# A change to a kernel

A Trainium2 kernel in raw Bass. Each change is traced through the code before it is run; then its result is given, and at the end why.

## The inputs

From the reference program:

~~~python
kernel_name = 'mk_flamingo_gated_d2_seqx_r4_42fb79'
~~~

The reference program's inputs, by name, type and shape:

~~~text
x: float32 [32, 128, 256]
ctx_1024: float32 [32, 128, 256]
fside_BxS2_0: float32 [32, 128]
g_xattn: float32 [2]
g_ffn: float32 [2]
L0_xattn_w_q: float32 [256, 256]
L0_xattn_b_q: float32 [256]
L0_xattn_w_k: float32 [256, 256]
L0_xattn_b_k: float32 [256]
L0_xattn_w_v: float32 [256, 256]
L0_xattn_b_v: float32 [256]
L0_xattn_w_o: float32 [256, 256]
L0_xattn_b_o: float32 [256]
L0_ffn_gamma: float32 [256]
L0_ffn_beta: float32 [256]
L0_ffn_Wg: float32 [8, 256]
L0_ffn_bg: float32 [8]
L0_ffn_W1: float32 [8, 1024, 256]
L0_ffn_b1: float32 [8, 1024]
L0_ffn_W2: float32 [8, 256, 1024]
L0_ffn_b2: float32 [8, 256]
L1_xattn_Wq: float32 [256, 256]
L1_xattn_Wk: float32 [256, 256]
L1_xattn_Wv: float32 [256, 256]
L1_xattn_Wo: float32 [256, 256]
L1_ffn_slot_query: float32 [1, 16, 256]
L1_ffn_d_Wq: float32 [256, 256]
L1_ffn_d_Wk: float32 [256, 256]
L1_ffn_d_Wv: float32 [256, 256]
L1_ffn_d_Wo: float32 [256, 256]
L1_ffn_d_bq: float32 [256]
L1_ffn_d_bk: float32 [256]
L1_ffn_d_bv: float32 [256]
L1_ffn_d_bo: float32 [256]
L1_ffn_c_Wq: float32 [256, 256]
L1_ffn_c_Wk: float32 [256, 256]
L1_ffn_c_Wv: float32 [256, 256]
L1_ffn_c_Wo: float32 [256, 256]
L1_ffn_c_bq: float32 [256]
L1_ffn_c_bk: float32 [256]
L1_ffn_c_bv: float32 [256]
L1_ffn_c_bo: float32 [256]
L1_ffn_e_ln_g: float32 [16, 256]
L1_ffn_e_ln_b: float32 [16, 256]
L1_ffn_e_W1: float32 [16, 256, 1024]
L1_ffn_e_b1: float32 [16, 1024]
L1_ffn_e_Wg: float32 [16, 256, 1024]
L1_ffn_e_bg: float32 [16, 1024]
L1_ffn_e_W2: float32 [16, 1024, 256]
L1_ffn_e_b2: float32 [16, 256]
~~~

## The kernel

This version passes the check below. Parts that the changes do not touch are left out, as marked.

~~~python
import itertools
from contextlib import ExitStack
import numpy as np
import concourse.bass as bass
from concourse import mybir
ALU = mybir.AluOpType
ACT = mybir.ActivationFunctionType
AX = mybir.AxisListType.X
F32 = mybir.dt.float32
I32 = mybir.dt.int32
U32 = mybir.dt.uint32
F32R = mybir.dt.float32r
BF16 = mybir.dt.bfloat16
P = 128
B, D, H = 32, 256, 16
DH = D // H
C = D // P
HC = H // C
G = 4
E0, F0 = 8, 1024
E1, F1, NS = 16, 1024, 16
PAIRS, SINGLES = B + 1, 6
UNITS = PAIRS + SINGLES
WROW = E0 + 4 * 1024
SETS = 6
EARLY_SETS = 4
STASH = 5
EARLY_PAIRS = 6
TOKENS = B * P
ROWS_EACH = TOKENS
SPARE = SINGLES + 2
DUMP = E0 * ROWS_EACH
ARENA = 33776
EPS = 1e-5
QSCALE = 0.25
# ... lines 36 to 43 stand in the diff
    def at(self, item, step):
        if isinstance(item, int):
            item = min(item, self.items - 1)
        return item * len(self.steps) + (self.steps.index(step) + 1 + self.base)
def build(nc, a, out):
    ctx = ExitStack()
    with ctx:
        def sb(name, shape, dt=F32):
            return ctx.enter_context(nc.sbuf_tensor(name, shape, dt))
        def sem(name):
            return ctx.enter_context(nc.semaphore(name))
        def track(name, steps, items=B, base=0):
            return Track(sem(name), steps.split(), items, base)
        x_all = sb("x_all", [P, B + 1, D])
        w_at = nc.sbuf_base
        w_sb = sb("w_sb", [P, len(WEIGHTS), C, D])
        row_sb = sb("row_sb", [P, len(ROWS), D])
        col_sb = sb("col_sb", [P, len(COLS), C])
# ... lines 62 to 93 left out
        cv = {}
        at = 0
# ... lines 96 to 99 left out
        row = {n: row_sb[:, i] for i, n in enumerate(ROWS)}
        col = {n: col_sb[:, i] for i, n in enumerate(COLS)}
# ... lines 102 to 114 left out
        xT = carve(C, P)
# ... lines 116 to 145 left out
        both = rounded("both_r", place[0], E0)
# ... lines 147 to 215 left out
        oT_all = carve(C, NS, B)
        fifth = place[0]
        yg = carve(2, 2, D)
        dVb = carve(2, D)
# ... lines 220 to 222 left out
        mk = carve(C, 2, NS)
# ... lines 224 to 237 left out
        oT2 = carve(C, NS, B)
        kT = carve(C, NS, B)
# ... lines 240 to 251 left out
        stash_ctx = [ctxT[:, 0], ctxT[:, 1], *(xh[:, n, :].rearrange("p (c t) -> p c t", c=C) for n in range(2)), xT]
# ... lines 253 to 269 left out
        slotT = dead[:, 2 * C * D:2 * C * D + C * NS].rearrange("p (c s) -> p c s", c=C)
        sqT = dead[:, 2 * C * D + C * NS:2 * C * D + 2 * C * NS].rearrange("p (c s) -> p c s", c=C)
        qbd = dead[:, 2 * C * D + 2 * C * NS:2 * C * D + 2 * C * NS + C * P].rearrange("p (c h s) -> p c h s", c=C, h=HC)
# ... lines 273 to 275 left out
        v2 = dead[:, 16 * P:32 * P].rearrange("p (c e s b) -> p c e s b", c=C, e=2, s=NS)
# ... lines 277 to 279 left out
        ckb = carve(2, 2, C, HC, NS)
# ... lines 281 to 289 left out
        ps = [psS[:, 0, :], psS[:, 1, :], psT[:, 0, :], psT[:, 1, :]]
# ... lines 291 to 299 left out
        def before(eng, s, value):
            if not isinstance(value, int) or value > 0:
                eng.wait_ge(s, value)
# ... lines 303 to 312 left out
        def valid(i):
            return not isinstance(i, int) or 0 <= i < B
# ... lines 315 to 348 left out
        def tables(dve):
            dve.wait_ge(ld_const, 16 * 5)
            nc.vector.tensor_copy(next_row[:, :], cv["first"])
            nc.vector.tensor_tensor(bvm[:, :, :], col["cbv"][:, :, None].to_broadcast([P, C, 2]),
                                    cv["parity"][:, None, :].to_broadcast([P, C, 2]), ALU.mult)
            nc.vector.tensor_scalar(nbeta[:, :], col["beta"], -1.0, None, ALU.mult)
            for n, name in ((1, "dbq"), (2, "cbq")):
                nc.vector.tensor_scalar(qcol[:, n, :], col[name], QSCALE, None, ALU.mult)
            for c in range(C):
                nc.vector.tensor_scalar(xn_columns[:, C + c, :], ones[:, :], col["beta"][:, c:c + 1], None, ALU.mult)
                last = nc.vector.tensor_scalar(xn_columns[:, c, :], ones[:, :], col["bv0"][:, c:c + 1], None, ALU.mult)
# ... lines 360 to 364 left out
        def folded_rows(dve):
            dve.wait_ge(setup_p, 1)
            nc.vector.tensor_tensor(row["bo0"], ps[7][:, 0:D], row["bo0"], ALU.add).then_inc(setup_v, 1)
            nc.vector.tensor_tensor(bg_sb[:, :], ps[7][:, D:D + E0], bg_sb[:, :], ALU.add).then_inc(setup_v, 1)
            for c in range(C):
                nc.vector.tensor_scalar(wg_sb[:, c, :], wg_sb[:, c, :], col["gamma"][:, c:c + 1], None, ALU.mult)
            dve.wait_ge(setup_a, 1)
            nc.vector.tensor_scalar(row["cbo"], row["cbo"], tg[:, 3:4], None, ALU.mult)
            dve.wait_ge(setup_v, 5)
            nc.vector.tensor_scalar(row["bo0"], row["bo0"], tg[:, 0:1], None, ALU.mult).then_inc(setup_v, 1)
        def attention(L):
# ... lines 376 to 379 left out
            kv_p = track(n + "kv_p", "K V", B if A else B - STASH)
            pre_p = track(n + "pre_p", "xT Q")
# ... lines 382 to 384 left out
            av_p = track(n + "av_p", "av")
            o_p = track(n + "o_p", "avT aT O")
            kv_a = track(n + "kv_a", "K V")
            pre_a = track(n + "pre_a", "xT Q")
            ex_a = track(n + "ex_a", "a b")
            m_a = track(n + "m_a", "mT")
            av_a = track(n + "av_a", "av aT")
            ln_v = track(n + "ln_v", "stats mean xh")
            mx_v = track(n + "mx_v", "h0 h1 hi rest mid lo")
            out_v = track(n + "out_v", "den att x")
            ln_g = track(n + "ln_g", "var rstd")
            if A:
                rt_p = track(n + "rt_p", "xnT lg")
                rk_p = track(n + "rk_p", "rank")
                rk_v = track(n + "rk_v", "oh both pos run ohp slot put")
                rt_a = track(n + "rt_a", "xnT")
                rt_v = track(n + "rt_v", "lg top idx keep")
                bias_g = track(n + "bias_g", "x")
                n2_v = track(n + "n2_v", "stats mean rv xn grow shift res")
                n2_g = track(n + "n2_g", "rstd")
            else:
                ld_y = [sem(n + "ld_y0"), sem(n + "ld_y1")]
                mix_v = track(n + "mix_v", "y0 y1")
# ... lines 408 to 415 stand in the diff
                st_x = [sem(n + "st_x0"), sem(n + "st_x1")]
                end_g = track(n + "end_g", "x")
                x1_g = track(n + "x1_g", "hi lo")
                a1_last.update(ctx=ld_ctx, v=x2_v, o=out_v, m=m_a, s=s_p)
            steps = range(-2, B + 4 if A else B + 5)
            if A:
                a0_last.update(ctx=ld_ctx)
            early = 1 if A else 3
            early_bank = (6, 7, 3)
            parts = ("v0",) if A else ("o1", "v1", "dv")
            ctx_first = 3 if A else early + STASH
            aT_v = Track(rest_v, ["lo"], B)
            ctx_g = Track(rest_g, ["hi", "lo"], B, -2 * ctx_first if A else 2 * (B - 3) - 2 * ctx_first)
            c_hi, c_lo = ctx0 if A else (ctx_hi, ctx_lo)
            def stashed(i):
                return not A and early <= i < early + STASH
            def kv(i):
                return i if A or i < early else i - STASH
            def ctx_of(i):
                return ctxT[:, i % 2] if A or i != 2 else ctx_more
            def sync(sp):
                for k in steps:
                    if A and k == B - 1:
                        sp.wait_ge(kv_p.sem, kv_p.at(B - 1, "V"))
# ... lines 440 to 463 left out
                    if valid(k + 3) and k + 3 >= (2 if A else early + STASH):
                        i = k + 3
                        if A or i >= early + STASH + 2:
                            sp.wait_ge(kv_p.sem, kv_p.at(kv(k + 1), "V"))
                        else:
                            sp.wait_ge(kv_p.sem, kv_p.at(early - 1, "V"))
                        sp.dma_start(ctxT[:, i % 2].rearrange("p c t -> p (c t)"), a["ctxT"][i]).then_inc(ld_ctx[i % 2], 16)
                    if A and valid(k):
                        before(sp, zeroed[k % 2], dma_at(k - 2, k % 2) if k >= 2 else 0)
                        sp.dma_start(xs_dram[0:DUMP, :].rearrange("(e r) d -> r e d", e=E0)[k * P:(k + 1) * P],
                                     zero[:, None, :].to_broadcast([P, E0, D])).then_inc(zeroed[k % 2], 16)
# ... lines 475 to 477 left out
            def tensor(pe):
                def scores(k, h):
                    if valid(k):
# ... lines 481 to 486 left out
                        if not A:
                            for b in range(2):
                                p = slice(32 * (2 * h + b), 32 * (2 * h + b) + 32)
                                nc.tensor.matmul(psS[:, b, :], mine[p, k % 8:k % 8 + 1].to_broadcast([32, P]),
                                                 fs3[p, k // 8, None, :].to_broadcast([32, 4, P]),
# ... lines 492 to 571 left out
                for k in steps:
# ... lines 573 to 578 left out
                    if valid(k - 2):
                        pe.wait_ge(av_a.sem, av_a.at(k - 2, "av"))
# ... lines 581 to 588 left out
                        values(k + 1, 6)
                    if A and k == B + 2:
                        ahead_keys(0)
                    if A and valid(k - 4):
                        pe.wait_ge(rk_v.sem, rk_v.at(k - 4, "both"))
                        before(pe, av_a.sem, av_a.at(k - 2, "av"))
                        for n_, m in enumerate((before_r[:, :], both_rows[:, :])):
                            last = nc.tensor.matmul(ps[4][:, n_ * E0:(n_ + 1) * E0], m, both[:, :], start=True, stop=True)
                        last.then_inc(rk_p.sem, 1)
                    if not A and valid(k - 4):
                        pe.wait_ge(n4_v.sem, n4_v.at(k - 4, "xh"))
                        before(pe, av_a.sem, av_a.at(k - 2, "av"))
                        for c in range(C):
                            last = nc.tensor.transpose(ps[4][:, c * P:(c + 1) * P], xc[:, c * P:(c + 1) * P], cv["ident"])
                        last.then_inc(x1_p.sem, 1)
                    if valid(k + 1):
                        pe.wait_ge(ln_v.sem, ln_v.at(k + 1, "xh"))
                        before(pe, pre_a.sem, pre_a.at(k, "xT"))
# ... lines 607 to 613 stand in the diff
                                                       cv["ident"])
                        last.then_inc(pre_p.sem, 1)
                    if not A and valid(k - 2):
                        pe.wait_ge(out_v.sem, out_v.at(k - 2, "att"))
                        for c in range(C):
                            last = nc.tensor.transpose(ps[7][:, c * P:(c + 1) * P],
                                                       att[:, c * HC:(c + 1) * HC, :].rearrange("p h d -> p (h d)"), cv["ident"])
                        last.then_inc(o_p.sem, 1)
                    if A and k == B + 2:
                        ahead_values(0)
                    if A and valid(k - 3):
                        pe.wait_ge(n2_v.sem, n2_v.at(k - 3, "xn"))
                        before(pe, av_a.sem, av_a.at(k - 2, "av"))
                        before(pe, rk_v.sem, rk_v.at(k - 4, "run") if valid(k - 4) else 0)
                        for c in range(C):
                            last = nc.tensor.transpose(ps[4][:, c * P:(c + 1) * P], xn[:, (k - 3) % 3, c * P:(c + 1) * P],
                                                       cv["ident"])
                        last.then_inc(rt_p.sem, 1)
                    scores(k, 1)
                    if A and valid(k - 2):
                        pe.wait_ge(out_v.sem, out_v.at(k - 2, "att"))
                        for c in range(C):
                            last = nc.tensor.transpose(ps[7][:, c * P:(c + 1) * P],
                                                       att[:, c * HC:(c + 1) * HC, :].rearrange("p h d -> p (h d)"), cv["ident"])
                        last.then_inc(o_p.sem, 1)
                    if not A and valid(k - 4):
                        pe.wait_ge(x1_a.sem, x1_a.at(k - 4, "xT"))
                        for m in range(C):
                            for c in range(C):
                                last = nc.tensor.matmul(ps[4][:, m * P:(m + 1) * P], qa[:, c, m * P:(m + 1) * P],
                                                        x_all[:, k - 4, c * P:(c + 1) * P], start=c == 0, stop=c == C - 1)
# ... lines 645 to 650 stand in the diff
                        last.then_inc(x2_p.sem, 1)
                    if valid(k + 1):
                        pe.wait_ge(pre_a.sem, pre_a.at(k + 1, "xT"))
                        if A and k == -1:
                            pe.wait_ge(ld_q, 16)
                        for m in range(C):
                            for c in range(C):
                                last = nc.tensor.matmul(ps[6][:, m * P:(m + 1) * P], wq[:, c, m * P:(m + 1) * P],
                                                        xT[:, c, :], start=c == 0, stop=c == C - 1)
                        last.then_inc(pre_p.sem, 1)
                    if A and valid(k - 3):
                        pe.wait_ge(rt_a.sem, rt_a.at(k - 3, "xnT"))
                        before(pe, rt_v.sem, rt_v.at(k - 4, "lg") if valid(k - 4) else 0)
                        for c in range(C):
                            last = nc.tensor.matmul(ps[5][:, D:D + E0], xnT[:, c, :], wg_sb[:, c, :],
                                                    start=c == 0, stop=c == C - 1)
                        last.then_inc(rt_p.sem, 1)
                    if valid(k - 2):
                        pe.wait_ge(av_a.sem, av_a.at(k - 2, "aT"))
                        if A:
                            for c in range(C):
                                last = nc.tensor.matmul(ps[7][:, D:2 * D], aT[:, c, :], wo[:, c, :],
                                                        start=c == 0, stop=c == C - 1)
                        else:
                            if k == 2:
                                pe.wait_ge(lo_g.sem, lo_g.at(0, "o1"))
                            pe.wait_ge(aT_v.sem, aT_v.at(k - 2, "lo"))
                            last = thrice(ps[7][:, D:2 * D], (aT_hi, aT_lo), split["o1"])
                        last.then_inc(o_p.sem, 1)
                    if not A and valid(k - 4):
                        before(pe, kv_a.sem, kv_a.at(k + 1, "V"))
                        before(pe, x2_a.sem, x2_a.at(k - 5, "pT"))
                        if k == 4:
                            pe.wait_ge(lo_g.sem, lo_g.at(0, "dv"))
                        pe.wait_ge(x1_g.sem, x1_g.at(k - 4, "lo"))
# ... lines 686 to 692 stand in the diff
                                last = nc.tensor.matmul(ps[5][32 * q:32 * q + 32, m * 2 * NS:(m + 1) * 2 * NS],
                                                        dVb[:, (k - 5) % 2, two], pnT[:, m, 32 * q:32 * q + 32],
                                                        start=True, stop=True)
                        last.then_inc(x2_p.sem, 1)
                    if valid(k):
                        pe.wait_ge(mx_v.sem, mx_v.at(k, "lo"))
                        before(pe, pre_a.sem, pre_a.at(k + 1, "Q"))
                        nc.tensor.matmul(ps[6][:, 0:P], m2[:, :, :, :].rearrange("p g e j -> p (g e j)"), ident_b[:, :],
                                         start=True, stop=True).then_inc(m_p.sem, 1)
                    if valid(k - 1):
                        pe.wait_ge(ex_a.sem, ex_a.at(k - 1, "b"))
                        pe.wait_ge(kv_a.sem, kv_a.at(k - 1, "V"))
                        before(pe, av_a.sem, av_a.at(k - 2, "av"))
                        if A:
                            before(pe, rt_a.sem, rt_a.at(k - 3, "xnT"))
                            before(pe, rk_v.sem, rk_v.at(k - 4, "run") if valid(k - 4) else 0)
                        else:
                            before(pe, x1_v.sem, x1_v.at(k - 4, "s1"))
# ... lines 711 to 718 left out
                    if A and k == B + 2:
                        pe.wait_ge(ld_prep, 48)
                        for m in range(C):
                            for c in range(C):
                                last = nc.tensor.matmul(ps[7][:, m * NS:(m + 1) * NS], prep_w[:, 0, c, m * P:(m + 1) * P],
# ... lines 724 to 727 left out
                    if A and k == B + 3:
# ... lines 729 to 735 left out
                        for m in range(C):
                            last = nc.tensor.matmul(ps[7][:, m:m + 1], qbd[:, m, :, :].rearrange("p h s -> p (h s)"),
                                                    col["dbk"][:, m:m + 1], start=True, stop=True)
# ... lines 739 to 742 left out
            def scalar(act):
                def keys(i, bank):
                    for par in range(2):
                        if A:
                            for c in range(C):
                                last = nc.scalar.activation(kbd[:, i % 3, c, par, :], ps[bank][:, c * P:(c + 1) * P],
                                                            ACT.Identity, bias=bkm[:, c, par:par + 1],
                                                            scale=cv["parity"][:, par:par + 1])
                        else:
                            last = nc.scalar.activation(kbd[:, i % 3, :, par, :],
                                                        ps[bank][:, 0:D].rearrange("p (c t) -> p c t", c=C), ACT.Identity,
                                                        bias=0.0, scale=cv["parity"][:, par:par + 1])
                    last.then_inc(kv_a.sem, 1)
                def values(i, bank):
                    nc.scalar.copy(vz[:, i % 3, :, 0, :], ps[bank][:, D:2 * D].rearrange("p (h d) -> p h d", h=H))\
                        .then_inc(kv_a.sem, 1)
                def stashed_keys(i):
                    for par in range(2):
                        last = nc.scalar.activation(kbd[:, i % 3, :, par, :],
                                                    stash[i - early][:, 0:D].rearrange("p (c t) -> p c t", c=C), ACT.Identity,
                                                    bias=0.0, scale=cv["parity"][:, par:par + 1])
                    last.then_inc(kv_a.sem, 1)
                def stashed_values(i):
                    nc.scalar.copy(vz[:, i % 3, :, 0, :], stash[i - early][:, D:2 * D].rearrange("p (h d) -> p h d", h=H))\
                        .then_inc(kv_a.sem, 1)
                def put_away(n):
                    act.wait_ge(stash_p, n + 1)
                    nc.scalar.copy(stash[n], ps[stash_bank[n]][:, :]).then_inc(stash_a, 1)
# ... lines 771 to 776 left out
                else:
                    nc.scalar.activation(table[:, :], ones[:, 0:1], ACT.Exp)
                    for i in range(early):
                        act.wait_ge(kv_p.sem, kv_p.at(i, "V"))
                        keys(i, early_bank[i])
                        values(i, early_bank[i])
                    for name in parts:
                        nc.scalar.copy(split[name][0][:, :, :], w[name]).then_inc(hi_a.sem, 1)
                for k in steps:
                    if A and k == 1:
                        act.wait_ge(ld_const, 16 * 5)
                        nc.scalar.activation(tg[:, :], gates[:, :], ACT.Tanh).then_inc(setup_a, 1)
                    if A and k == 1:
                        act.wait_ge(setup_p, 1)
                        act.wait_ge(ld_kv, 16)
                        for name in parts:
                            nc.scalar.copy(split[name][0][:, :, :], w[name]).then_inc(hi_a.sem, 1)
                    if A and 8 <= k < 24:
                        o = E0 + (k - 8) * 256
                        if k == 8:
                            act.wait_ge(ld_ring, 16)
                        nc.scalar.copy(wb_hi[:, 0, o:o + 256], wb_raw[:, 0, o:o + 256]).then_inc(first_hi, 1)
                    if valid(k - 2):
# ... lines 800 to 805 stand in the diff
                                             bias=0.0 if A else fsT[:, k - 1:k]).then_inc(ex_a.sem, 1)
                    if valid(k + 1) and stashed(k + 1):
                        before(act, st_p.sem, st_p.at(k - 2, "b"))
                        stashed_keys(k + 1)
                        before(act, av_p.sem, av_p.at(k - 2, "av"))
                        stashed_values(k + 1)
                    elif valid(k + 1) and k + 1 >= early:
                        act.wait_ge(kv_p.sem, kv_p.at(kv(k + 1), "V"))
                        before(act, st_p.sem, st_p.at(k - 2, "b"))
                        keys(k + 1, 6)
                        before(act, av_p.sem, av_p.at(k - 2, "av"))
                        values(k + 1, 6)
                    if not A and valid(k - 4):
                        act.wait_ge(x1_p.sem, x1_p.at(k - 4, "xT"))
                        before(act, x1_p.sem, x1_p.at(k - 5, "V"))
                        before(act, st_x[(k - 5) % 2], dma_at(k - 5, (k - 5) % 2) if k >= 5 else 0)
                        nc.scalar.copy(x_all[:, k - 4], ps[4][:, 0:D]).then_inc(x1_a.sem, 1)
                    if valid(k + 1):
                        act.wait_ge(pre_p.sem, pre_p.at(k + 1, "xT"))
                        before(act, pre_p.sem, pre_p.at(k, "Q"))
                        nc.scalar.copy(xT.rearrange("p c t -> p (c t)"), ps[5][:, 0:D]).then_inc(pre_a.sem, 1)
                    if A and k == -1:
                        act.wait_ge(kv_p.sem, kv_p.at(0, "V"))
                        values(0, 7)
                    if not A and valid(k - 2):
# ... lines 831 to 834 left out
                        nc.scalar.copy(aT if A else aT_hi[:, :, :], ps[7][:, 0:D].rearrange("p (c t) -> p c t", c=C))\
                            .then_inc(av_a.sem, 1)
                    if A and valid(k - 3):
                        act.wait_ge(rt_p.sem, rt_p.at(k - 3, "xnT"))
                        nc.scalar.copy(xnT.rearrange("p c t -> p (c t)"), ps[4][:, 0:D]).then_inc(rt_a.sem, 1)
# ... lines 840 to 843 left out
                    if A and valid(k - 2):
# ... lines 845 to 848 left out
                        nc.scalar.copy(aT if A else aT_hi[:, :, :], ps[7][:, 0:D].rearrange("p (c t) -> p c t", c=C))\
# ... lines 850 to 856 left out
                    if not A and valid(k - 5):
                        act.wait_ge(x2_p.sem, x2_p.at(k - 5, "pT"))
                        before(act, x2_p.sem, x2_p.at(k - 6, "av"))
                        nc.scalar.copy(pnT.rearrange("p c t -> p (c t)"), ps[5][:, 0:D]).then_inc(x2_a.sem, 1)
# ... lines 861 to 867 left out
                    if valid(k):
                        act.wait_ge(m_p.sem, m_p.at(k, "mT"))
                        nc.scalar.copy(mT[:, :], ps[6][:, 0:P]).then_inc(m_a.sem, 1)
                    if not A and valid(k - 4):
                        act.wait_ge(x1_v.sem, x1_v.at(k - 4, "neg"))
                        before(act, x2_v.sem, x2_v.at(k - 5, "pn"))
                        for c in range(C):
                            nc.scalar.activation(sc[:, c, :], sc[:, c, :], ACT.Exp, bias=snx[:, c:c + 1],
                                                 accum_out=sz[:, c:c + 1]).then_inc(x1_a.sem, 1)
            def vector(dve):
                if not A:
                    nc.vector.memset(m2[:, :, :, :].rearrange("p g e j -> p (g e j)"), 0.0)
                for k in steps:
# ... lines 881 to 894 left out
                    cur, nxt, out_i, ln_i, rt_i, sl_i = k, k + 2, k - 2, k - 3, k - (3 if A else 4), k - (4 if A else 5)
# ... lines 896 to 898 left out
                    if A and valid(sl_i):
                        dve.wait_ge(rt_v.sem, rt_v.at(sl_i, "keep"))
                        nc.vector.tensor_tensor(oh2, top_idx[:, sl_i, :, None].to_broadcast([P, 2, E0]),
                                                cv["iota8"][:, None, :].to_broadcast([P, 2, E0]), ALU.is_equal)\
# ... lines 903 to 913 left out
                    if not A and valid(sl_i):
                        dve.wait_ge(x1_a.sem, x1_a.at(sl_i, "e1"))
                        nc.vector.reciprocal(srz, sz).then_inc(x2_v.sem, 1)
                        dve.wait_ge(x2_v.sem, x2_v.at(sl_i, "rz"))
                        before(dve, x2_p.sem, x2_p.at(sl_i - 1, "pT"))
                        nc.vector.tensor_tensor(pn, sc, srz[:, :, None].to_broadcast([P, C, P]), ALU.mult)\
                            .then_inc(x2_v.sem, 1)
# ... lines 921 to 925 left out
                    if valid(out_i):
# ... lines 927 to 931 left out
                        nc.vector.tensor_tensor(att, avT[:, :, 0, :], rden[:, :, None].to_broadcast([P, H, DH]),
# ... lines 933 to 968 left out
                    if A and valid(sl_i):
                        dve.wait_ge(rk_v.sem, rk_v.at(sl_i, "run"))
                        nc.vector.tensor_tensor(ohp2, oh2, pos2[:, None, :].to_broadcast([P, 2, E0]), ALU.mult)\
# ... lines 972 to 1000 left out
                    if not A and valid(rt_i):
                        dve.wait_ge(x1_p.sem, x1_p.at(rt_i, "s"))
                        before(dve, x2_v.sem, x2_v.at(sl_i, "pn"))
                        for c in range(C):
                            nc.vector.tensor_scalar(sc[:, c, :], ps[4][:, c * P:(c + 1) * P], qac[:, c:c + 1], None,
                                                    ALU.add, ALU.max, accum_out=smx[:, c:c + 1]).then_inc(x1_v.sem, 1)
                        dve.wait_ge(x1_v.sem, x1_v.at(rt_i, "s1"))
                        nc.vector.tensor_scalar(snx, smx, -1.0, None, ALU.mult).then_inc(x1_v.sem, 1)
                    if valid(nxt):
                        dve.wait_ge(ln_g.sem, ln_g.at(nxt, "rstd"))
                        before(dve, pre_p.sem, pre_p.at(k, "xT"))
                        nc.vector.tensor_scalar(xh[:, nxt % 2, :], x_all[:, nxt + 1], mv[:, 0, 0:1], rstd[:, 0, 1:2],
                                                ALU.subtract, ALU.mult).then_inc(ln_v.sem, 1)
                    if A and valid(rt_i):
                        dve.wait_ge(rt_p.sem, rt_p.at(rt_i, "lg"))
                        nc.vector.tensor_tensor(lg, ps[5][:, D:D + E0], bg_sb[:, :], ALU.add).then_inc(rt_v.sem, 1)
                        dve.wait_ge(rt_v.sem, rt_v.at(rt_i, "lg"))
                        nc.vector.max(top_val[:, rt_i, :], lg).then_inc(rt_v.sem, 1)
                        dve.wait_ge(rt_v.sem, rt_v.at(rt_i, "top"))
                        nc.vector.max_index(idx8[:, :], top_val[:, rt_i, :], lg).then_inc(rt_v.sem, 1)
                        dve.wait_ge(rt_v.sem, rt_v.at(rt_i, "idx"))
                        nc.vector.tensor_copy(top_idx[:, rt_i, :], idx8[:, 0:2]).then_inc(rt_v.sem, 1)
                    if not A and valid(ln_i):
                        dve.wait_ge(n4_g.sem, n4_g.at(ln_i, "rstd"))
                        before(dve, x1_p.sem, x1_p.at(ln_i - 1, "xT"))
                        nc.vector.tensor_scalar(xc, x_all[:, ln_i + 1], mv[:, 1, 0:1], rstd[:, 1, 1:2],
                                                ALU.subtract, ALU.mult).then_inc(n4_v.sem, 1)
                    if valid(out_i):
                        dve.wait_ge(o_p.sem, o_p.at(out_i, "O"))
                        if A:
                            dve.wait_ge(bias_g.sem, bias_g.at(out_i, "x"))
                        nc.vector.scalar_tensor_tensor(out=x_all[:, out_i + 1], in0=ps[7][:, D:2 * D],
                                                       scalar=tg[:, L:L + 1], in1=x_all[:, out_i + 1],
                                                       op0=ALU.mult, op1=ALU.add).then_inc(out_v.sem, 1)
                    if A and valid(ln_i):
                        dve.wait_ge(n2_v.sem, n2_v.at(ln_i, "shift"))
                        nc.vector.tensor_scalar(x_all[:, ln_i + 1], x_all[:, ln_i + 1], rs[:, 0:1], rs[:, 1:2],
                                                ALU.mult, ALU.subtract).then_inc(n2_v.sem, 1)
# ... lines 1039 to 1052 stand in the diff
                                                ALU.add).then_inc(x2_v.sem, 1)
                    if A and k == 1:
                        folded_rows(dve)
                    if A and k == B + 3:
                        dve.wait_ge(prep_p, 1)
                        for m in range(C):
                            nc.vector.tensor_scalar(sqT[:, m, :], ps[7][:, m * NS:(m + 1) * NS], QSCALE, qcol[:, 1, m:m + 1],
                                                    ALU.mult, ALU.add).then_inc(prep_v, 1)
                        dve.wait_ge(prep_v, 2)
                        nc.vector.tensor_tensor(qbd, sqT[:, :, None, :].to_broadcast([P, C, HC, NS]),
                                                cv["mask8"][:, None, :, None].to_broadcast([P, C, HC, NS]), ALU.mult)\
                            .then_inc(prep_v, 1)
            def gpsimd(pool):
                def rsqrt(t, j, i, vname, rname):
                    nc.gpsimd.tensor_tensor(rstd[:, j, 0:1], mv[:, j, 1:2], eps_sb[:, :], ALU.add).then_inc(t.sem, 1)
                    pool.wait_ge(t.sem, t.at(i, vname))
                    nc.gpsimd.tensor_tensor(rstd[:, j, 1:2], rstd[:, j, 0:1], mhalf[:, :], ALU.pow).then_inc(t.sem, 1)
                def gather(i):
# ... lines 1071 to 1081 left out
                for k in steps:
                    if not A and valid(k + 3) and k >= -1:
                        gather(k + 3)
                    if A and valid(k - 3):
                        pool.wait_ge(n2_v.sem, n2_v.at(k - 3, "rv"))
                        before(pool, n2_v.sem, n2_v.at(k - 4, "shift"))
                        nc.gpsimd.tensor_tensor(rq, rv, mhalf[:, :].to_broadcast([P, 2]), ALU.pow).then_inc(n2_g.sem, 1)
# ... lines 1089 to 1096 left out
                    if A and valid(k - 1):
# ... lines 1098 to 1100 left out
                        nc.gpsimd.tensor_tensor(x_all[:, k], x_all[:, k], row["bo0"], ALU.add).then_inc(bias_g.sem, 1)
# ... lines 1102 to 1106 left out
                    if not A and valid(k - 4):
                        pool.wait_ge(x1_a.sem, x1_a.at(k - 4, "xT"))
                        before(pool, x1_p.sem, x1_p.at(k - 5, "V"))
# ... lines 1110 to 1113 left out
                    if valid(k + 2) and k + 2 >= ctx_first:
                        i = k + 2
                        pool.wait_ge(ld_ctx[i % 2], dma_at(i, i % 2) if A else 16 * ((i - early - STASH) // 2 + 2))
                        if i > ctx_first:
                            pool.wait_ge(kv_p.sem, kv_p.at(kv(i - 1), "V"))
# ... lines 1119 to 1122 left out
                    if not A and valid(k - 4):
                        pool.wait_ge(n4_v.sem, n4_v.at(k - 4, "xh"))
                        nc.gpsimd.tensor_tensor(x_all[:, k - 3], x_all[:, k - 3], row["cbo"], ALU.add).then_inc(end_g.sem, 1)
# ... lines 1126 to 1152 left out
        def routing():
            def vector(dve):
                tt, ts, stt = nc.vector.tensor_tensor, nc.vector.tensor_scalar, nc.vector.scalar_tensor_tensor
                s, at = route_v.sem, lambda step: route_v.at(0, step)
                def ue(v):
                    return v[:, None, :].to_broadcast([P, PAIRS, E0])
# ... lines 1159 to 1163 left out
                tt(blk, cnt[:, :, None].to_broadcast([P, E0, B]), cv["thr"][:, None, :].to_broadcast([P, E0, B]),
# ... lines 1165 to 1187 left out
                tt(ucmp, cv["iotau"][:, 0:PAIRS, None].to_broadcast([P, PAIRS, E0]), ue(pend[:, 1:]), ALU.is_ge).then_inc(s, 1)
# ... lines 1189 to 1201 left out
                tt(ex, top_val[:, :, :], top_val[:, :, 0, None].to_broadcast([P, B, E0]), ALU.subtract).then_inc(s, 1)
            def scalar(act):
                for n in range(2, STASH):
                    act.wait_ge(stash_p, n + 1)
                    nc.scalar.copy(stash[n], ps[stash_bank[n]][:, :]).then_inc(stash_a, 1)
# ... lines 1207 to 1210 left out
        def lone_units(dve):
            tt, ts, stt = nc.vector.tensor_tensor, nc.vector.tensor_scalar, nc.vector.scalar_tensor_tensor
            s, at = ones_v.sem, lambda step: ones_v.at(0, step)
            def ue(v):
                return v[:, None, :].to_broadcast([P, SINGLES, E0])
# ... lines 1216 to 1222 left out
            tt(lcmp, iota[:, :, None].to_broadcast([P, SINGLES, E0]), ue(lcum), ALU.is_ge).then_inc(s, 1)
# ... lines 1224 to 1258 left out
        def moe0():
# ... lines 1260 to 1436 left out
            def scalar(act):
                def tokens_out(u):
                    act.wait_ge(x_p.sem, x_p.at(u, "x"))
                    before(act, up_p.sem, up_p.at(u - 1, "b3"))
                    if pair(u):
                        for c in range(C):
                            last = nc.scalar.activation(xT_hi[:, c, :], ps[0][:, c * 2 * P:(c + 1) * 2 * P], ACT.Identity,
                                                        bias=col["beta"][:, c:c + 1], scale=col["gamma"][:, c:c + 1])
# ... lines 1445 to 1450 left out
                    else:
                        act.wait_ge(x_v.sem, x_v.at(PAIRS - 1, "lo"))
                        for c in range(C):
                            nc.scalar.activation(xoff[:, c, 0:P], ps[0][:, c * 2 * P:c * 2 * P + P], ACT.Identity,
                                                 bias=col["beta"][:, c:c + 1], scale=col["gamma"][:, c:c + 1])\
                                .then_inc(x_a.sem, 1)
                def rounded_half(u, n, h):
# ... lines 1458 to 1461 left out
                    last = nc.scalar.copy(wb_hi[:, b, o:o + F0], wb_raw[:, b, o:o + F0])
# ... lines 1463 to 1486 left out
            def vector(dve):
# ... lines 1488 to 1490 left out
                def tokens_rest(u):
                    dve.wait_ge(x_a.sem, x_a.at(u, "off"))
                    before(dve, up_p.sem, up_p.at(u - 1, "b3"))
                    for c in range(C):
                        last = nc.vector.scalar_tensor_tensor(out=xT_lo[:, c, :], in0=ps[0][:, c * 2 * P:(c + 1) * 2 * P],
                                                              scalar=col["gamma"][:, c:c + 1], in1=xoff[:, c, :],
# ... lines 1497 to 1502 left out
                for u in range(UNITS):
# ... lines 1504 to 1522 left out
                    nc.vector.tensor_tensor(yb[:, u % 2, 0:n, :], ps[5][:, 0:n * D].rearrange("p (t d) -> p t d", t=n),
                                            b2_sb[:, bass.ds(e, 1), :].to_broadcast([P, n, D]), ALU.add).then_inc(y_v.sem, 1)
            return sync, tensor, scalar, vector, gpsimd
        def moe1():
# ... lines 1527 to 1677 left out
            def scalar(act):
                def normalised(t):
                    act.wait_ge(pj.sem, pj.at(t, "hT"))
                    nc.scalar.copy(hT[:, :, t, :], ps[3][:, 0:D].rearrange("p (c r) -> p c r", c=C)).then_inc(aj.sem, 1)
                def slot_keys(t):
                    act.wait_ge(kv_p.sem, kv_p.at(t, "k"))
                    for m in range(C):
                        last = nc.scalar.activation(kT[:, m, 4 * t:4 * t + 4, :].rearrange("p s b -> p (s b)"),
                                                    ps[6][:, m * P:(m + 1) * P], ACT.Identity, bias=col["cbk"][:, m:m + 1])
                    last.then_inc(kv_a.sem, 1)
                    act.wait_ge(kv_p.sem, kv_p.at(t, "v"))
                    for m in range(C):
                        for par in range(2):
                            last = nc.scalar.activation(v2[:, m, par, 4 * t:4 * t + 4, :].rearrange("p s b -> p (s b)"),
                                                        ps[0][:, m * P:(m + 1) * P], ACT.Identity,
                                                        bias=bvm[:, m, par:par + 1], scale=cv["parity"][:, par:par + 1])
# ... lines 1694 to 1698 left out
                for t in range(T):
# ... lines 1700 to 1716 left out
                    nc.scalar.copy(ugT[:, 0:4, :].rearrange("p f r -> p (f r)"), ps[2][:, :]).then_inc(ac2.sem, 1)
                    act.wait_ge(pe2.sem, pe2.at(t, "o2"))
                    nc.scalar.copy(oT2[:, :, 4 * t:4 * t + 4, :].rearrange("p c s b -> p c (s b)"),
# ... lines 1720 to 1724 left out
            def vector(dve):
                def slots_out(t):
                    dve.wait_ge(pj.sem, pj.at(t, "o"))
                    nc.vector.tensor_tensor(orow[:, t, :], ps[0][:, 0:D], row["dbo"], ALU.add).then_inc(va.sem, 1)
# ... lines 1729 to 1769 left out
        def combine():
# ... lines 1771 to 1798 left out
            def tensor(pe):
# ... lines 1800 to 1811 left out
                def values(q):
                    before(pe, v_a.sem, v_a.at(q - 1, "v3"))
                    for m in range(C):
                        for j in range(4):
                            for r in range(4):
                                c, rows = (r + j) % 4, slice(32 * r, 32 * r + 32)
                                last = nc.tensor.matmul(ps[3 + j][32 * c:32 * c + 32, m * D:(m + 1) * D],
                                                        v2[rows, m, :, :, 4 * q + j], w["co"][rows, m, :],
# ... lines 1820 to 1848 left out
            def scalar(act):
                def values(q, half):
                    act.wait_ge(v_p.sem, v_p.at(q, "v"))
                    before(act, o_p.sem, o_p.at(2 * q - 3, "o"))
                    for j in (2 * half, 2 * half + 1):
                        nc.scalar.copy(cvo[:, q % 2, j].rearrange("p c d -> p (c d)"), ps[3 + j][:, :]).then_inc(v_a.sem, 1)
                for i in range(N + 1):
                    if ok(i - 1):
                        act.wait_ge(t_p.sem, t_p.at(i - 1, "pT"))
                        before(act, o_p.sem, o_p.at(i - 3, "o"))
                        nc.scalar.copy(cpT[:, (i - 1) % 2].rearrange("p c t -> p (c t)"), ps[2][:, :]).then_inc(t_a.sem, 1)
# ... lines 1860 to 1870 left out
            def vector(dve):
                dve.wait_ge(m1_last["kv"].sem, m1_last["kv"].at(B // 8 - 1, "k"))
                pair_keys(nc.vector, 0).then_inc(k_v, 1)
                for i in range(N + 2):
                    if ok(i):
# ... lines 1876 to 1880 left out
                        nc.vector.tensor_tensor(heads(csc[:, i % 2]), heads(s),
                                                cmx.rearrange("p b h -> p (b h)")[:, :, None].to_broadcast([P, 2 * H, NS]),
# ... lines 1883 to 1891 left out
                    if ok(i):
# ... lines 1893 to 1900 left out
                        nc.vector.tensor_tensor(heads(cpn), heads(e), r[:, :, None].to_broadcast([P, 2 * H, NS]), ALU.mult)\
                            .then_inc(p_v.sem, 1)
            def pair_keys(engine, i):
                for b in range(2):
                    turn = HC - 2 * ((2 * i + b) % 4)
                    last = engine.tensor_tensor(ckb[:, i % 2, b], kT[:, :, None, :, 2 * i + b].to_broadcast([P, C, HC, NS]),
                                                cv["mask16"][:, None, turn:turn + HC, None].to_broadcast([P, C, HC, NS]),
# ... lines 1908 to 1915 left out
        def setup():
            def sync(sp):
# ... lines 1918 to 1927 left out
                for dst, src in ((w_sb[:, 3].rearrange("p c d -> p (c d)"), squares[:, 3 * C * D:4 * C * D]),
# ... lines 1929 to 1931 left out
                                 (row_sb[:, :, :].rearrange("p n d -> p (n d)"), a["rows"].partition_broadcast(P))):
# ... lines 1933 to 1936 left out
                sp.dma_start(xs_dram[DUMP:, :].rearrange("(n p) d -> p n d", p=P),
                             zero[:, None, :].to_broadcast([P, SPARE, D])).then_inc(zero_dump, 16)
            def vector(dve):
# ... lines 1940 to 1946 left out
                nc.vector.tensor_scalar(qcol[:, 0, :], col["bq0"], QSCALE, None, ALU.mult)
                nc.vector.tensor_copy(ident_b[:, :], cv["ident"])
                nc.vector.tensor_tensor(bkm[:, :, :], col["bk0"][:, :, None].to_broadcast([P, C, 2]),
                                        cv["parity"][:, None, :].to_broadcast([P, C, 2]), ALU.mult).then_inc(setup_v, 1)
# ... lines 1951 to 1960 left out
                    block.sync(chained(0))
                if of[1]:
                    block.tensor(chained(1))
                if of[2]:
                    block.scalar(chained(2))
                if of[3]:
                    block.vector(chained(3))
                if of[4]:
                    block.gpsimd(chained(4))
        stages = attention(0), routing(), moe0(), attention(1), moe1(), combine()
        run(setup(), *stages)
def arrange(i):
    f = {k: np.ascontiguousarray(v) for k, v in i.items()}
    def chunks(m):
        return m.reshape(-1, P, m.shape[-1]).transpose(1, 0, 2).reshape(P, -1)
    p = "L1_ffn_"
    by_tile = [8 * c + 2 * r + h for r in range(4) for c in range(C) for h in range(2)]
    heads = (DH * np.array(by_tile)[:, None] + np.arange(DH)).reshape(-1)
# ... lines 1979 to 1987 stand in the diff
                            np.broadcast_to(np.arange(UNITS + 1), (P, UNITS + 1)),
                            np.broadcast_to(ROWS_EACH * np.arange(E0), (P, E0)),
                            np.full((P, E0), ROWS_EACH),
                            (t[:, None] // DH) % 2 == np.arange(2),                             (t[:, None] % 32 < 12) & (t[:, None] % 4 == np.arange(4)),
                            np.where(t[:, None] % 32 % 3 > np.arange(2), -1, 0), t[:, None] % 32 // 3 == np.arange(8),
                            t[:, None] // DH == np.arange(2 * HC) % HC,
                            np.broadcast_to([1.0, 1.0 + EPS], (P, 2)), np.broadcast_to([EPS, EPS * EPS], (P, 2))],
                           axis=1).astype(np.float32)
    w12 = np.concatenate([
        f["L0_ffn_b1"].reshape(E0, F0 // P, P).transpose(0, 2, 1),
        f["L0_ffn_W1"].transpose(0, 2, 1).reshape(E0, C, P, F0).transpose(0, 2, 1, 3).reshape(E0, P, C * F0),
        f["L0_ffn_W2"].transpose(0, 2, 1).reshape(E0, F0 // P, P, D).transpose(0, 2, 1, 3).reshape(E0, P, -1)], axis=2)
    r = np.arange(P)
    sel = np.concatenate([4 * t4 + r[None, :] // B == np.arange(E1)[:, None] for t4 in range(E1 // 4)], axis=1)
    slots = np.zeros((4, 2 * DH, 12 * P), np.float32)
    slots[:, 0:E1, 0:4 * P] = sel
    slots[0, 0:E1, 4 * P:8 * P] = np.concatenate([f[p + "slot_query"][0], f[p + "e_ln_g"]], axis=1)
    slots[1, 0:E1, 4 * P:8 * P] = np.concatenate([f[p + "e_b2"], f[p + "e_ln_b"]], axis=1)
# ... lines 2006 to 2019 left out
    s = {
        "dq": chunks(f[p + "d_Wq"]), "dkT": chunks(f[p + "d_Wk"].T),
        "slotT": f[p + "slot_query"][0].T.reshape(C, P, NS).transpose(1, 0, 2).reshape(P, -1),
# ... lines 2023 to 2026 left out
        "rows": np.stack(rows).reshape(1, -1), "cols": np.stack(cols).reshape(-1, P).T,
# ... lines 2028 to 2042 left out
~~~

## The check

Each version is built for the chip and then run in the instruction-level simulator with its race detector on. The run must end, and the outputs must be finite and agree with the reference within bounds. A version can fail by a data race, a semaphore race, a deadlock, NaN or inf, wrong values, a read of memory that it has not written, or a refusal by the build. The simulator fills memory that was never written with NaN and refuses most reads of bytes that still belong to an earlier tile. The race detector takes semaphore waits and drains, with what follows from them, as order. Queue order serves between TensorE's matmuls and transposes, except in the row-tile case below; on another engine it does not order a compute instruction's write after an earlier compute instruction's read, whatever the distance. It also counts as data races, when nothing orders them, two engines on one PSUM bank and 32-partition quadrant, reads included; two matmuls from different row tiles of one tiling mode into one bank and quadrant; and two Pool instructions in which different Q7 cores both read or both write the same 16 partitions, the cores being counted from each operand's start partition. A wait on an engine's compute instruction covers its earlier compute instructions. Most reads of SBUF or PSUM bytes last written under another tensor's name are refused, padding included.

## Change 1, to the kernel above

~~~diff
--- before.py
+++ after.py
@@ -36,8 +36,8 @@
 CONSTS = {"ident": 128, "tri": 128, "mask8": 8, "iota8": 8, "thr": 32, "iotau": UNITS + 1, "first": 8, "dsh": 8,
           "parity": 2, "pick": 4, "part": 2, "mine": 8, "mask16": 16, "lnmul": 2, "lnadd": 2}
 WEIGHTS = ["q0", "k0", "v0", "o0", "q1", "k1", "v1", "o1", "dv", "do", "cq", "ck", "cv", "co"]
-ROWS = ["bo0", "dbv", "dbo", "cbo"]
-COLS = ["bq0", "bk0", "bv0", "dbq", "dbk", "cbq", "cbk", "cbv", "gamma", "beta"]
+ROWS = ["bo0", "dbo", "cbo"]
+COLS = ["bq0", "bk0", "bv0", "dbq", "dbk", "cbq", "cbk", "cbv", "gamma", "beta", "dbv"]
 class Track:
     def __init__(self, sem, steps, items, base=0):
         self.sem, self.steps, self.items, self.base = sem, steps, items, base
@@ -408,8 +408,8 @@
                 n4_v = track(n + "n4_v", "stats mean xh")
                 n4_g = track(n + "n4_g", "var rstd")
                 x1_p = track(n + "x1_p", "xT s V")
-                x1_a = track(n + "x1_a", "xT e0 e1")
-                x1_v = track(n + "x1_v", "s0 s1 neg V")
+                x1_a = track(n + "x1_a", "xT e0 e1 V")
+                x1_v = track(n + "x1_v", "s0 s1 neg")
                 x2_p = track(n + "x2_p", "pT av")
                 x2_a = track(n + "x2_a", "pT")
                 x2_v = track(n + "x2_v", "rz pn mask sum")
@@ -607,7 +607,7 @@
                         if A:
                             before(pe, rt_v.sem, rt_v.at(k - 4, "lg") if valid(k - 4) else 0)
                         else:
-                            before(pe, x1_v.sem, x1_v.at(k - 5, "V"))
+                            before(pe, x1_a.sem, x1_a.at(k - 5, "V"))
                             before(pe, x2_v.sem, x2_v.at(k - 6, "mask"))
                         for c in range(C):
                             last = nc.tensor.transpose(ps[5][:, c * P:(c + 1) * P], xh[:, (k + 1) % 2, c * P:(c + 1) * P],
@@ -645,6 +645,7 @@
                         last.then_inc(x1_p.sem, 1)
                     if not A and valid(k - 5):
                         pe.wait_ge(x2_v.sem, x2_v.at(k - 5, "pn"))
+                        pe.wait_ge(x1_a.sem, x1_a.at(k - 5, "V"))
                         before(pe, pre_a.sem, pre_a.at(k + 1, "xT"))
                         for c in range(C):
                             last = nc.tensor.transpose(ps[5][:, c * P:(c + 1) * P], pn[:, c, :], cv["ident"])
@@ -686,7 +687,7 @@
                         thrice(ps[5][:, D:2 * D], (x1_hi, x1_lo), split["dv"]).then_inc(x1_p.sem, 1)
                     if not A and valid(k - 5):
                         pe.wait_ge(x2_a.sem, x2_a.at(k - 5, "pT"))
-                        pe.wait_ge(x1_v.sem, x1_v.at(k - 5, "V"))
+                        pe.wait_ge(x1_a.sem, x1_a.at(k - 5, "V"))
                         for m in range(C):
                             for q in range(4):
                                 two = slice(m * P + 32 * q, m * P + 32 * q + 32)
@@ -800,6 +801,10 @@
                         act.wait_ge(av_p.sem, av_p.at(k - 2, "av"))
                         before(act, o_p.sem, o_p.at(k - 3, "avT"))
                         nc.scalar.copy(avS.rearrange("p g t -> p (g t)"), ps[4][:, :]).then_inc(av_a.sem, 1)
+                    if not A and valid(k - 5):
+                        act.wait_ge(x1_p.sem, x1_p.at(k - 5, "V"))
+                        before(act, x2_v.sem, x2_v.at(k - 6, "mask"))
+                        nc.scalar.copy(dVb[:, (k - 5) % 2, :], ps[5][:, D:2 * D]).then_inc(x1_a.sem, 1)
                     if valid(k - 1):
                         act.wait_ge(st_p.sem, st_p.at(k - 1, "a"))
                         nc.scalar.activation(pT[:, 2:4, :], psT[:, :, :], ACT.Exp,
@@ -1039,14 +1044,12 @@
                     if not A and valid(sl_i):
                         dve.wait_ge(x2_p.sem, x2_p.at(sl_i, "av"))
                         before(dve, x2_v.sem, x2_v.at(sl_i - 1, "sum"))
-                        nc.vector.tensor_tensor(mk, ps[5][:, 0:C * 2 * NS].rearrange("p (c h s) -> p c h s", c=C, h=2),
-                                                cv["parity"][:, None, :, None].to_broadcast([P, C, 2, NS]),
-                                                ALU.mult).then_inc(x2_v.sem, 1)
-                    if not A and valid(rt_i):
-                        dve.wait_ge(x1_p.sem, x1_p.at(rt_i, "V"))
-                        before(dve, x2_p.sem, x2_p.at(rt_i - 1, "av"))
-                        nc.vector.tensor_tensor(dVb[:, rt_i % 2, :], ps[5][:, D:2 * D], row["dbv"], ALU.add)\
-                            .then_inc(x1_v.sem, 1)
+                        for c in range(C):
+                            last = nc.vector.scalar_tensor_tensor(
+                                out=mk[:, c], in0=ps[5][:, c * 2 * NS:(c + 1) * 2 * NS].rearrange("p (h s) -> p h s", h=2),
+                                scalar=col["dbv"][:, c:c + 1], in1=cv["parity"][:, :, None].to_broadcast([P, 2, NS]),
+                                op0=ALU.add, op1=ALU.mult)
+                        last.then_inc(x2_v.sem, 1)
                     if not A and valid(sl_i):
                         dve.wait_ge(x2_v.sem, x2_v.at(sl_i, "mask"))
                         nc.vector.tensor_reduce(oT_all[:, :, :, sl_i], mk.rearrange("p c h s -> p c s h"), AX,
@@ -1979,9 +1982,9 @@
     squares = [f["L0_xattn_w_q"], f["L0_xattn_w_k"], f["L0_xattn_w_v"][:, heads], f["L0_xattn_w_o"][heads],
                f["L1_xattn_Wq"].T, f["L1_xattn_Wk"].T, f["L1_xattn_Wv"].T[:, heads], f["L1_xattn_Wo"].T[heads],
                f[p + "d_Wv"], f[p + "d_Wo"], f[p + "c_Wq"], f[p + "c_Wk"], f[p + "c_Wv"], f[p + "c_Wo"]]
-    rows = [f["L0_xattn_b_o"], f[p + "d_bv"], f[p + "d_bo"], f[p + "c_bo"]]
+    rows = [f["L0_xattn_b_o"], f[p + "d_bo"], f[p + "c_bo"]]
     cols = [f["L0_xattn_b_q"], f["L0_xattn_b_k"], f["L0_xattn_b_v"][heads], f[p + "d_bq"], f[p + "d_bk"], f[p + "c_bq"], f[p + "c_bk"], f[p + "c_bv"],
-            f["L0_ffn_gamma"], f["L0_ffn_beta"]]
+            f["L0_ffn_gamma"], f["L0_ffn_beta"], f[p + "d_bv"]]
     t = np.arange(P)
     const = np.concatenate([np.eye(P), t[:, None] < t[None, :], t[:, None] // DH == np.arange(HC),
                             np.broadcast_to(np.arange(E0), (P, E0)), np.broadcast_to(P * np.arange(B), (P, B)),
~~~

### Trace

**Step 1. Hunks in order.**
- Constants: `"dbv"` leaves `ROWS` (4 to 3) and joins the end of `COLS` (10 to 11), so `row_sb` is [P,3,256] and `col_sb` is [P,11,2].
- Tracks: `x1_a` becomes "xT e0 e1 V"; `x1_v` becomes "s0 s1 neg".
- TensorE, xT transposes into `ps[5]`: the wait on V(k-5) moves to `x1_a`.
- TensorE, pT transposes into `ps[5]`: a new wait on `x1_a` V(k-5).
- TensorE, av matmuls: the dVb wait moves to `x1_a`.
- ScalarE: a new copy of `ps[5][:, D:2*D]` into `dVb[:, (k-5)%2]`, incrementing `x1_a`.
- VectorE: mask becomes two `scalar_tensor_tensor` with `col["dbv"]`; the dVb block is removed.
- Host: `rows` and `cols` follow.

**Step 2. Names and data.** `cols` ends with `f[p + "d_bv"]` and `COLS` ends with "dbv". `np.stack(cols).reshape(-1, P).T` gives [128, 22], and column 2·10+c holds features c·128+p, which is `col["dbv"][:, c]`. `rows` is bo0, dbo, cbo, in the order of `ROWS`. The load of the rows takes the whole of `row_sb`; the line that loads the columns is left out, but it served the other ten columns. `tables` on VectorE already reads `col["cbv"]` and `col["beta"]` in the passing version, so the column tile is present long before attention(1). Space falls by 1024 bytes and grows by 8 per partition.

**Step 3. Is the arithmetic the same?** Before, dV + bv was weighted by `pn` and summed over 128 tokens. `pn` is `sc` times `srz`, the reciprocal of the sum `sz` of the same exponentials, so the weights sum to 1 and the bias may be added after the sum. The av matmul takes columns `m*P + 32*q` to +32 of dVb to partitions 32q to 32q+32 and free columns m·32 to m·32+32, so partition p of chunk m is feature m·128+p. The new op computes (av + dbv)·parity. Parity is `(t // DH) % 2 == h`: one h is 1 and the other 0, and the reduction over h keeps av + dbv once. Adding after the mask would differ, but `op0=ALU.add, op1=ALU.mult` has the right order.

**Step 4. Operands.** `in0` is [128,32] of PSUM seen as (2,16); `out=mk[:, c]` is [128,2,16]; `in1` is parity broadcast to [128,2,16] in SBUF; the scalar is [P,1] in SBUF. The Trainium skill's PSUM page allows VectorE one tensor input from PSUM, and pointer scalars do not count. The copy reads fp32 PSUM and writes SBUF on ScalarE, which has both ports.

**Step 5. Do the counts match the queues?** ScalarE at k=4 increments xT(0), e0, e1: `x1_a` is 3. At k=5 V(0) makes 4, at the top of the iteration, then xT(1)=5, e0=6, e1=7. `at(0,"V")`=4, `at(1,"xT")`=5, `at(1,"e1")`=7. In a middle trip, k=15, V(10)=44 precedes xT(11)=45. At k=36, the last of `range(-2, B + 5)`, V(31)=128. `x1_v` gets two increments from the accumulating ops and one from neg: 3 per item. `x2_v` keeps four, since only `last` of the mask pair increments. One engine supplies each track, so no wait has two sources.

**Step 6. Can the new ScalarE wait close a cycle?** ScalarE at iteration k waits `x1_p` V(k-5), which TensorE issues at iteration k-1, and `x2_v` mask(k-6), which VectorE issues at k-1 (`sl_i` = k-5). That mask needs av(k-6) at TensorE k-1, which needs `x2_a` pT(k-6) from ScalarE k-1 and `x1_a` V(k-6), also from ScalarE k-1. TensorE's V(k-5) needs `kv_a` V(k), emitted by ScalarE at k-1, and `x1_g` lo(k-5). At iteration k TensorE's xT transposes wait V(k-5), which the ScalarE issues after the avS copy, whose printed waits are `av_p.at(k - 2)` and `o_p.at(k - 3, "avT")`, both TensorE k-1. Every printed edge points to an earlier iteration or an earlier place. Some VectorE lines (933 to 968) are left out; they are not altered.

**Step 7. Bank 5: ScalarE V read against VectorE mask read.** Formerly both were on VectorE. The PSUM page counts even two reads by different engines as a collision. At k=10, ScalarE reads for V(5). Mask(4) is waited for by `before(act, x2_v.sem, x2_v.at(k - 6, "mask"))`, and the value 4·4+3=19 covers both halves of the pair, the first being earlier on VectorE. Mask(5) waits `x2_p` av(5), and that matmul waits `x1_a` V(5). So the read lies between two masks. At k=5 there is no mask(-1), and `at` gives -1, no wait.

**Step 8. Bank 5: TensorE writes against the ScalarE V read.** On TensorE at iteration 9 come V(5), then av(4) into the same bank. Does the read for V(5) start while av(4) is writing? Mask(4) needs `x2_p` av(4), so no. The next TensorE writes into bank 5 among the printed lines are xT(11) at k=10, after `x1_a` V(5), and pT(5), after the same. Once k+1 ≥ 32 the xT block vanishes (k=31 onward), and the added `pe.wait_ge(x1_a.sem, x1_a.at(k - 5, "V"))` before pT carries the order. V(6) at k=10 then follows in TensorE order. Mask(4) before pT(5) at the tail: pn(5) is on VectorE after mask(4), and pT waits pn(5).

**Step 9. dVb itself.** Slot (k-5)%2 is rewritten by V(k-5) after av(k-7) read it. Mask(k-6) follows av(k-6), which follows av(k-7): ordered. The reader av(k-5) waits `x1_a` V(k-5). The first writes, k=5 and k=6, go over arena bytes of an earlier stage. V(0) on TensorE waits `kv_a`, `x1_g` and, through the chain of n4_v, VectorE instructions of attention(1), so ScalarE's write comes after the earlier work of those engines.

**Step 10. Waits lost with the removed block.** VectorE no longer waits `x1_p` V(rt_i) or `x2_p` av(rt_i-1) there. Who leaned on them? The next `sc` write waits `x1_p` s(rt_i), later in TensorE order than V(rt_i-1), and pn(sl_i-1's successor) explicitly; `xc` waits `x1_p` xT; `pn` waits `x2_p` pT(sl_i-1); the mask waits `x2_p` av itself. `mk` is still guarded by `before(dve, x2_v.sem, x2_v.at(sl_i - 1, "sum"))`, and sum waits mask. In step 9's terms the last item also holds: av(31) waits V(31)=128, and sum(31) follows it, so `a1_last` through `x2_v` covers the new copy.

**Step 11. Weighing.** No printed line still asks `x1_v` for "V" or `row` for "dbv"; uses in unseen lines cannot be judged. The riskiest new access is ScalarE's read of `ps[5]` beside VectorE's mask read and TensorE's transposes; the mask(k-6) wait closes the first side and the two `x1_a` V waits close the other. The forecast is that the version will pass.

Verdict before the run: it passes the check (chance of passing: 90 in 100).

### Result

The version passed the check. It also gave the right result on a Trainium2 chip.

## Why change 1 passed

A near version failed with a data race:

~~~text
PsumBankConflict: PSUM bank conflict (core 0): PE WRITE(ps5) and the earlier Activation READ(ps5) both use PSUM bank 5, partitions 0-31, and nothing orders them: the earlier instruction is Activation instruction #1572 and engine PE is only synchronized with Activation instructions through #1571.
Prior Instruction I-19261 : ACT TensorCopy wait:S[a1_x2_v]>=123 out=[dt.float32@arena_set+30912:[[33776, 128], [1, 256]]] in=[dt.float32@ps5_set+256:[[512, 128], [1, 256]]]  update:S[a1_x1_a]++1
[cut]
~~~

From that version to this one:

~~~diff
--- before.py
+++ after.py
@@ -646,4 +646,5 @@
                     if not A and valid(k - 5):
                         pe.wait_ge(x2_v.sem, x2_v.at(k - 5, "pn"))
+                        pe.wait_ge(x1_a.sem, x1_a.at(k - 5, "V"))
                         before(pe, pre_a.sem, pre_a.at(k + 1, "xT"))
                         for c in range(C):
~~~

The riskiest place is PSUM bank 5 once `dVb` is filled from ScalarE. The copy `nc.scalar.copy(dVb[:, (k - 5) % 2, :], ps[5][:, D:2 * D])` reads the bank that TensorE soon overwrites with the pT transposes.

While the xT block runs, its wait on `x1_a.at(k - 5, "V")` orders the read first. That block stops after k=30. For k=31 to 35 the s matmuls, earlier in TensorE order, wait `x1_a.at(k - 4, "xT")`, an increment that ScalarE makes after V(k-5). At k=36 both blocks are gone: `valid(37)` and `valid(32)` are false.

The near version failed there. Its prior instruction waits `a1_x2_v` >= 123 = 4·30+3, which is mask(30), so k=36 and the read is V(31). PE was synchronized only through Activation #1571, one instruction short of the read, #1572. The message names no PE instruction; the write is likely the pT(31) transposes.

The two versions differ only in `pe.wait_ge(x1_a.sem, x1_a.at(k - 5, "V"))` before pT. With it, TensorE waits for 128. The rule comes from the message and the check's text: two engines on one bank and quadrant need an order, reads included. The Trainium skill's PSUM page says such a pair collides on the chip even at disjoint columns. This version also ran correctly on a chip; the near version there: not run.

The trace in hindsight. The forecast was right. Step 8 decided it: it saw the xT block vanish and named the added wait before pT. Step 8 stopped short of the exact trip: for k=31 to 35 the s matmuls' wait on `x1_a.at(k - 4, "xT")` already covers V(k-5), so the added line alone carries the order at k=36 only. The recount holds elsewhere: mask(4)=19, V(10)=44, V(31)=128, and 1024 bytes saved against 8 added. The result settles the column load in step 2, the left-out VectorE lines in step 6, and in step 9 the first `dVb` writes over arena bytes of an earlier stage, which rested on a chain not fully printed.

To carry over. When a PSUM read moves to another engine in a software pipeline, check the last trips for each later TensorE write to that bank: a wait that covered the read may sit in a block whose `valid` test has already turned false.
